# A change to a kernel

A Trainium2 kernel in raw Bass. Each change is traced through the code before it is run; then its result is given, and at the end why.

## The kernel

This version passes the check below. Lines that stand in the diff are not repeated here, as marked.

~~~python
from contextlib import ExitStack
import numpy as np
import concourse.bass as bass
from concourse import mybir
F32 = mybir.dt.float32
F32R = mybir.dt.float32r
I32 = mybir.dt.int32
ALU = mybir.AluOpType
ACT = mybir.ActivationFunctionType
P = 128
# ... lines 11 to 31 stand in the diff
    NB = B // BLOCK
    NM = NB * BATCHES
# ... lines 34 to 40 stand in the diff
        def bank(name):
# ... lines 42 to 49 stand in the diff
        small_sb = sb("small_sb", [KR, 2, CHUNKS, D])
# ... lines 51 to 61 stand in the diff
        b1_sb = sb("b1_sb", [P, N1])
        b2_sb = sb("b2_sb", [P, N2])
        h1 = sb("h1", [P, N1, BLOCK])
# ... lines 65 to 85 stand in the diff
        one_hot_ready = sem("one_hot_ready")
# ... lines 87 to 101 stand in the diff
        h2_ready = sem("h2_ready")
# ... lines 103 to 116 stand in the diff
            sp.dma_start(ids_sb[:], ids).then_inc(ids_in, 16)
            for k in range(LOOKED_UP):
                if k:
                    sp.dma_start(small_ids_sb[:, k, :],
                                 small_ids[:, k, :].to_broadcast([KR, B])).then_inc(small_ids_in[k], 16)
                if k >= 2:
                    sp.wait_ge(high_ready, (k - 1) * CHUNKS // 2)
                    sp.wait_ge(low_ready, (k - 1) * CHUNKS // 2)
                for c in range(0, CHUNKS, 2):
                    sp.dma_start(small_sb[:, k % 2, c:c + 2, :],
# ... lines 127 to 142 stand in the diff
        @block.gpsimd
        def _(pool):
            nc.gpsimd.memset(ident[:], 0.0).then_inc(ident_zeroed, 1)
            pool.wait_ge(ident_zeroed, 1)
            nc.gpsimd.affine_select(out=ident[:], in_=ident[:], compare_op=ALU.not_equal, fill=1.0, base=0,
# ... lines 148 to 163 stand in the diff
                        pool.wait_ge(transposed, (m - BATCHES) * FILLS + t // 2 + 1)
                    nc.gpsimd.indirect_dma_start(
                        rows[:, slot, :], None, table,
                        bass.IndirectOffsetOnAxis(ap=row_ids[:, m * GATHERS + t:m * GATHERS + t + 1], axis=0)).then_inc(gathered[slot], 16)
        @block.vector
# ... lines 169 to 175 stand in the diff
                if c == 0:
                    dve.wait_ge(small_ids_in[k], 16)
                if i >= RING:
                    dve.wait_ge(chunk_used, i - RING + 1)
                nc.vector.tensor_scalar(one_hot[:, i % RING, :], small_ids_sb[:, k, :], chunk_rows_sb[:, c:c + 1],
                                        None, ALU.is_equal).then_inc(one_hot_ready, 1)
                if i % 2 == 1:
                    dve.wait_ge(high_ready, (i + 1) // 2)
# ... lines 184 to 231 stand in the diff
            act.dma_start(chunk_rows_sb[:], chunk_rows).then_inc(chunk_rows_in, 16)
# ... lines 233 to 258 stand in the diff
                    nc.scalar.activation(h1[:, n, :], mlp_ps[n % 2][:, 0:BLOCK], ACT.Relu,
                                         bias=b1_sb[:, n:n + 1]).then_inc(h1_ready, 1)
            def relu2(b, banks):
                for n in range(N2):
                    act.wait_ge(l2_done, b * N2 + (n + 1))
                    nc.scalar.activation(h2[:, n, :], banks[n][:, 0:BLOCK], ACT.Relu,
                                         bias=b2_sb[:, n:n + 1]).then_inc(h2_ready, 1)
            def keep_y(b):
                act.wait_ge(l3_done, b + 1)
                nc.scalar.copy(y[:, bass.ds(b * BLOCK, BLOCK)], mlp_ps[0][0:1, 0:BLOCK]).then_inc(y_ready, 1)
            for k in range(LOOKED_UP):
                for c in range(0, CHUNKS, 2):
                    i = k * CHUNKS + c
                    if i >= RING:
                        act.wait_ge(chunk_used, i + 2 - RING)
                    act.wait_ge(small_in[k][c // 2], 16)
                    nc.scalar.copy(high[:, i % RING:i % RING + 2, :],
# ... lines 276 to 314 stand in the diff
            nc.scalar.copy(y[:, (NB - 1) * BLOCK:], mlp_ps[0][0:1, 0:BLOCK]).then_inc(y_ready, 1)
        @block.tensor
        def _(pe):
            def look_up(k):
                if k >= 2:
                    pe.wait_ge(found_kept, k - 1)
                for c in range(CHUNKS):
                    i = k * CHUNKS + c
                    pe.wait_ge(one_hot_ready, i + 1)
                    if c % 2 == 0:
                        pe.wait_ge(high_ready, i // 2 + 1)
                        pe.wait_ge(low_ready, i // 2 + 1)
                    for part in (high, low):
                        for d in range(DC):
                            last = nc.tensor.matmul(
# ... lines 330 to 346 stand in the diff
                    for c in range(DC):
                        at = (2 * c + t % 2) * P
# ... lines 349 to 373 stand in the diff
                for n in range(N2):
                    last = nc.tensor.matmul(banks[n][:, 0:BLOCK], w2_sb[:, k, n * P:(n + 1) * P],
                                            h1[:, k, :], start=(k == 0), stop=(k == N1 - 1))
# ... lines 377 to 385 stand in the diff
                    last = nc.tensor.matmul(mlp_ps[0][0:1, 0:BLOCK], w3_sb[:, k:k + 1], h2[:, k, :],
                                            start=(k == 0), stop=(k == N2 - 1))
# ... lines 388 to 426 stand in the diff
                layer1_chunk(NB - 1, n)
                if n:
                    layer2_part(NB - 1, n - 1, found_ps[0])
            layer2_part(NB - 1, N1 - 1, found_ps[0])
            layer3(NB - 1)
def kernel(**inputs):
    import concourse.bacc as bacc
    from concourse.bass_utils import run_bass_kernel_spmd
    a = {k: np.asarray(v) for k, v in inputs.items()}
    ids, dense = a["ids"], a["dense_ctx"]
    B, F = ids.shape
    nb, nm = B // BLOCK, B // SAMPLES
# ... lines 439 to 453 stand in the diff
    assert kr <= P and kr * chunks == n_rows and all(tables[f].shape[0] == n_rows for f in looked_up)
# ... lines 455 to 476 stand in the diff
        "w3": a["W_top3"].reshape(-1, P).T,
    }
    arrays = {k: np.ascontiguousarray(v) for k, v in arrays.items()}
    nc = bacc.Bacc("TRN2", target_bir_lowering=False, num_devices=1)
    args = [nc.dram_tensor(k, v.shape, mybir.dt.from_np(v.dtype), kind="ExternalInput").ap() for k, v in arrays.items()]
    args.append(nc.dram_tensor("out", (1, B), F32, kind="ExternalOutput").ap())
    build_tower(nc, *args)
    got = run_bass_kernel_spmd(nc, [arrays], core_ids=[0]).results[0]["out"]
    return got.reshape(B, 1)
~~~

## The check

Each version is built for the chip and then run in the instruction-level simulator with its race detector on. The run must end, and the outputs must be finite and agree with the reference within bounds. A version can fail by a data race, a semaphore race, a deadlock, NaN or inf, wrong values, a read of memory that it has not written, or a refusal by the build. The simulator fills memory that was never written with NaN and refuses most reads of bytes that still belong to an earlier tile.

## Change 1, to the kernel above

~~~diff
--- before.py
+++ after.py
@@ -11,21 +11,22 @@
 Q = 32
 QUADS = P // Q
 N_FIELDS = 32
-KEPT = 4
-WIDE = 2
-LOOKED_UP = KEPT - WIDE
+LOOKED_UP = 4
 GROUP = P // N_FIELDS
 BATCH = 8
+HALF = BATCH // 2
 SAMPLES = BATCH * GROUP
 BLOCK = 128
 BATCHES = BLOCK // SAMPLES
+UNIT = 2
 PER_GATHER = P // SAMPLES
-GATHERS = (N_FIELDS - KEPT) // PER_GATHER
+GATHERS = (N_FIELDS - LOOKED_UP) // PER_GATHER
 FILLS = (GATHERS + 1) // 2
 SLOTS = BATCHES * GATHERS
 JJ = N_FIELDS // QUADS
+ACT_SAMPLES = 1
 RING = 8
-def build_tower(nc, table, ids, small_tables, small_ids, chunk_rows, dense, w1, b1, w2, b2, w3, out):
+def build_tower(nc, table, ids, small_tables, small_ids, chunk_rows, dense, w1, w1d, b1, w2, b2, w3, out):
     D = table.shape[1]
     DC = D // P
     B = out.shape[1]
@@ -34,7 +35,8 @@
     H1, H2 = w1.shape[2], w2.shape[2]
     N1, N2 = H1 // P, H2 // P
     KR, CHUNKS = chunk_rows.shape
-    assert N_FIELDS == Q and GROUP == QUADS and DC == 2 and FILLS == BATCH // 2 and 1 <= WIDE <= 2 <= LOOKED_UP and CHUNKS % 2 == 0
+    assert N_FIELDS == Q and GROUP == QUADS and DC == 2 and CHUNKS % 2 == 0
+    assert FILLS == BATCH // 2 == LOOKED_UP and BATCHES == 2 * UNIT
     with ExitStack() as ctx:
         def sb(name, shape, dt=F32):
             return ctx.enter_context(nc.sbuf_tensor(name, shape, dt))
@@ -42,8 +44,8 @@
             return ctx.enter_context(nc.psum_tensor(name, [P, 512], F32))
         def sem(name):
             return ctx.enter_context(nc.semaphore(name))
-        ids_sb = sb("ids_sb", [P, 2, NM * GATHERS + NB * WIDE], I32)
-        row_ids = sb("row_ids", [P, NM * GATHERS + NB * WIDE], I32)
+        ids_sb = sb("ids_sb", [P, 2, NM * GATHERS], I32)
+        row_ids = sb("row_ids", [P, NM * GATHERS], I32)
         ident = sb("ident", [P, P])
         small_ids_sb = sb("small_ids_sb", [KR, LOOKED_UP, B], I32)
         chunk_rows_sb = sb("chunk_rows_sb", [KR, CHUNKS])
@@ -51,11 +53,13 @@
         high = sb("high", [KR, RING, D], F32R)
         low = sb("low", [KR, RING, D], F32R)
         one_hot = sb("one_hot", [KR, RING, B], F32R)
-        kept = sb("kept", [P, DC, B, KEPT])
-        wide_rows = sb("wide_rows", [P, WIDE, D])
+        kept = sb("kept", [P, DC, B, LOOKED_UP])
         rows = sb("rows", [P, SLOTS, D])
-        xt = sb("xt", [P, 2, DC, SAMPLES, N_FIELDS])
+        xt = sb("xt", [P, 2, DC, 2, SAMPLES, N_FIELDS], F32R)
+        squares = sb("squares", [P, 2, UNIT * BATCH, N_FIELDS])
         pairs = sb("pairs", [P, JJ, BLOCK])
+        dense_sb = sb("dense_sb", [dense.shape[0], B])
+        w1d_sb = sb("w1d_sb", [dense.shape[0], H1])
         w1_sb = sb("w1_sb", [P, JJ, H1])
         w2_sb = sb("w2_sb", [P, N1, H2])
         w3_sb = sb("w3_sb", [P, N2])
@@ -65,21 +69,18 @@
         h2 = sb("h2", [P, N2, BLOCK])
         y = sb("y", [1, B])
         xt_ps = [bank(f"xt_ps{n}") for n in range(2)]
-        dots_ps = [ctx.enter_context(nc.psum_tensor(f"dots_ps{n}", [P, BATCH, P], F32)) for n in range(2)]
-        found_ps = [[dots_ps[n][:, c * 4:(c + 1) * 4, :].rearrange("p g s -> p (g s)") for c in range(DC)]
+        dots_ps = [ctx.enter_context(nc.psum_tensor(f"dots_ps{n}", [P, HALF, 2, P], F32)) for n in range(2)]
+        found_ps = [[dots_ps[n][:, c * 2:(c + 1) * 2, :, :].rearrange("p g h s -> p (g h s)") for c in range(DC)]
                     for n in range(2)]
         mlp_ps = [bank(f"mlp_ps{n}") for n in range(2)]
-        wide_ps = mlp_ps[1]
         ids_in = sem("ids_in")
         small_in = [[sem(f"small_in{k}_{c}") for c in range(0, CHUNKS, 2)] for k in range(LOOKED_UP)]
         small_ids_in = [sem(f"small_ids_in{k}") for k in range(LOOKED_UP)]
         chunk_rows_in = sem("chunk_rows_in")
         weights_in = sem("weights_in")
         biases_in = sem("biases_in")
-        dense_in = sem("dense_in")
         ident_zeroed = sem("ident_zeroed")
         ident_set = sem("ident_set")
-        pairs_zeroed = sem("pairs_zeroed")
         ids_ready = sem("ids_ready")
         high_ready = sem("high_ready")
         low_ready = sem("low_ready")
@@ -87,15 +88,16 @@
         chunk_used = sem("chunk_used")
         found_kept = sem("found_kept")
         gathered = [sem(f"gathered{n}") for n in range(SLOTS)]
-        wide_gathered = [sem(f"wide_gathered{w}") for w in range(WIDE)]
-        wide_transposed = sem("wide_transposed")
-        wide_moved = sem("wide_moved")
         transposed = sem("transposed")
-        xt_moved = sem("xt_moved")
-        kept_placed = sem("kept_placed")
+        a_ready = sem("a_ready")
+        b_ready = sem("b_ready")
+        kept_a_ready = sem("kept_a_ready")
+        kept_b_ready = sem("kept_b_ready")
         dots_done = sem("dots_done")
-        dots_moved_dve = sem("dots_moved_dve")
-        dots_moved_act = sem("dots_moved_act")
+        aa_taken = sem("aa_taken")
+        dots_taken = sem("dots_taken")
+        moved_act = sem("moved_act")
+        moved_dve = sem("moved_dve")
         l1_done = sem("l1_done")
         h1_ready = sem("h1_ready")
         l2_done = sem("l2_done")
@@ -103,14 +105,24 @@
         l3_done = sem("l3_done")
         y_ready = sem("y_ready")
         stored = sem("stored")
-        dense_rows = [pairs[Q * q + Q - 1:Q * q + Q, :, :] for q in range(dense.shape[1])]
-        def dot_squares(n, samples):
-            for s in samples:
+        def earlier(b, n, by):
+            return (b, n - by) if n >= by else (b - 1, n - by + BATCHES)
+        def xt_fill(half, part, u):
+            fields = min(2, GATHERS - 2 * u) * PER_GATHER
+            at = 2 * PER_GATHER * u
+            return xt[:, half, :, part, :, at:at + fields].rearrange("d c s f -> d c f s"), fields
+        def fill_ps(u, fields):
+            return xt_ps[u % 2][:].rearrange("d (c f s) -> d c f s", c=DC, s=SAMPLES)[:, :, 0:fields, :]
+        def square(n, h, s, product):
+            at = (n % UNIT) * BATCH + h * HALF
+            return (squares[Q * s:Q * (s + 1), n // UNIT, at:at + HALF, :],
+                    dots_ps[h][Q * s:Q * (s + 1), :, product, Q * s:Q * (s + 1)])
+        def moves(unit, of):
+            for s in (range(ACT_SAMPLES), range(ACT_SAMPLES, GROUP))[of]:
                 for q in range(QUADS):
-                    col = s * Q + n * BATCH
-                    yield (pairs[Q * q:Q * q + Q - 1, :, col:col + BATCH],
-                           dots_ps[n % 2][Q * s:Q * s + Q - 1, :, Q * s + JJ * q:Q * s + JJ * (q + 1)]
-                           .rearrange("i g j -> i j g"))
+                    col = s * Q + unit * UNIT * BATCH
+                    yield (pairs[Q * q:Q * (q + 1), :, col:col + UNIT * BATCH],
+                           squares[Q * s:Q * (s + 1), unit, :, JJ * q:JJ * (q + 1)].rearrange("i g j -> i j g"))
         block = ctx.enter_context(nc.Block())
         @block.sync
         def _(sp):
@@ -127,16 +139,11 @@
                                  small_tables[k][:, c:c + 2, :]).then_inc(small_in[k][c // 2], 16)
             for to, source in ((b1_sb, b1), (b2_sb, b2), (w3_sb, w3)):
                 sp.dma_start(to[:], source).then_inc(biases_in, 16)
-            sp.wait_ge(pairs_zeroed, 1)
-            for q in range(len(dense_rows)):
-                sp.dma_start(dense_rows[q], dense[0, q]).then_inc(dense_in, 16)
             for j in range(JJ):
                 sp.dma_start(w1_sb[:, j, :], w1[:, j, :]).then_inc(weights_in, 16)
+            sp.dma_start(w1d_sb[:], w1d).then_inc(weights_in, 16)
             sp.dma_start(w2_sb[:], w2).then_inc(weights_in, 16)
-            with sp.Fori(1, NB) as b:
-                sp.wait_ge(l1_done, N1 * b)
-                for q in range(len(dense_rows)):
-                    sp.dma_start(dense_rows[q], dense[bass.ds(b, 1), q]).then_inc(dense_in, 16)
+            sp.dma_start(dense_sb[:], dense).then_inc(weights_in, 16)
             sp.wait_ge(y_ready, NB)
             sp.dma_start(out, y[:]).then_inc(stored, 16)
             sp.wait_ge(stored, 16)
@@ -148,16 +155,6 @@
                                     pattern=[[-1, P]], channel_multiplier=1).then_inc(ident_set, 1)
             pool.wait_ge(ids_ready, 1)
             for m in range(NM):
-                if m % BATCHES == 0:
-                    b = m // BATCHES
-                    if b:
-                        pool.wait_ge(wide_transposed, b)
-                    for w in range(WIDE):
-                        at = NM * GATHERS + b * WIDE + w
-                        nc.gpsimd.indirect_dma_start(
-                            wide_rows[:, w, :], None, table,
-                            bass.IndirectOffsetOnAxis(ap=row_ids[:, at:at + 1], axis=0)
-                        ).then_inc(wide_gathered[w], 16)
                 for t in range(GATHERS):
                     slot = m % BATCHES * GATHERS + t
                     if m >= BATCHES and t % 2 == 0:
@@ -169,7 +166,43 @@
         def _(dve):
             dve.wait_ge(ids_in, 16)
             nc.vector.tensor_tensor(row_ids[:], ids_sb[:, 0, :], ids_sb[:, 1, :], ALU.add).then_inc(ids_ready, 1)
-            nc.vector.memset(pairs[:], 0.0).then_inc(pairs_zeroed, 1)
+            def take_b(b, n, u):
+                dve.wait_ge(a_ready, b * BATCHES * FILLS + (n * FILLS + u + 1))
+                to, fields = xt_fill(n % 2, 1, u)
+                nc.vector.tensor_tensor(to, fill_ps(u, fields), xt_fill(n % 2, 0, u)[0],
+                                        ALU.subtract).then_inc(b_ready, 1)
+            def take_kept_b(b, n):
+                dve.wait_ge(kept_a_ready, b * BATCHES + (n + 1))
+                nc.vector.tensor_tensor(xt[:, n % 2, :, 1, :, N_FIELDS - LOOKED_UP:],
+                                        kept[:, :, bass.ds((b * BATCHES + n) * SAMPLES, SAMPLES), :],
+                                        xt[:, n % 2, :, 0, :, N_FIELDS - LOOKED_UP:],
+                                        ALU.subtract).then_inc(kept_b_ready, 1)
+            def take_dots(b, n, h):
+                dve.wait_ge(aa_taken, b * BATCHES * 2 + (2 * n + h + 1))
+                for s in range(GROUP):
+                    to, ab = square(n, h, s, 1)
+                    last = nc.vector.tensor_tensor(to, ab, to, ALU.add)
+                last.then_inc(dots_taken, 1)
+            def move(b, unit):
+                dve.wait_ge(dots_taken, b * BATCHES * 2 + (unit + 1) * UNIT * 2)
+                for to, source in moves(unit, 1):
+                    last = nc.vector.tensor_copy(to, source)
+                last.then_inc(moved_dve, 1)
+            def step(b, n, first):
+                if not (first and n < 2):
+                    take_dots(*earlier(b, n, 2), 1)
+                take_b(b, n, 0)
+                if n == BATCHES - 1:
+                    if not first:
+                        dve.wait_ge(l1_done, N1 * b)
+                    move(b, 0)
+                if n == 1 and not first:
+                    move(b - 1, 1)
+                take_b(b, n, 1)
+                take_dots(*earlier(b, n, 1), 0)
+                take_kept_b(b, n)
+                take_b(b, n, 2)
+                take_b(b, n, 3)
             dve.wait_ge(chunk_rows_in, 16)
             for i in range(LOOKED_UP * CHUNKS):
                 k, c = divmod(i, CHUNKS)
@@ -184,48 +217,19 @@
                     at = (i - 1) % RING
                     nc.vector.tensor_tensor(low[:, at:at + 2, :], small_sb[:, k % 2, c - 1:c + 1, :],
                                             high[:, at:at + 2, :], ALU.subtract).then_inc(low_ready, 1)
-            def place_kept(m, half):
-                nc.vector.tensor_copy(xt[:, half, :, :, N_FIELDS - KEPT:],
-                                      kept[:, :, bass.ds(m * SAMPLES, SAMPLES), :]).then_inc(kept_placed, 1)
-            def move_batch(n):
-                for to, source in dot_squares(n, range(GROUP // 2, GROUP)):
-                    last = nc.vector.tensor_copy(to, source)
-                last.then_inc(dots_moved_dve, 1)
-            def place_next(b):
-                dve.wait_ge(wide_moved, b + 2)
-                place_kept((b + 1) * BATCHES, 0)
-                dve.wait_ge(dots_done, (b + 1) * BATCHES)
-                place_kept((b + 1) * BATCHES + 1, 1)
-            dve.wait_ge(found_kept, LOOKED_UP)
-            dve.wait_ge(wide_moved, 1)
-            place_kept(0, 0)
-            place_kept(1, 1)
-            dve.wait_ge(pairs_zeroed, 1)
-            for n in range(BATCHES):
-                if n == BATCHES - 1:
-                    place_next(0)
-                dve.wait_ge(dots_done, n + 1)
-                if n < BATCHES - 2:
-                    place_kept(n + 2, n % 2)
-                move_batch(n)
-            with dve.Fori(1, NB - 1) as b:
+                if c == CHUNKS - 1 and k:
+                    take_b(0, 0, k - 1)
+            take_b(0, 0, FILLS - 1)
+            take_kept_b(0, 0)
+            for n in range(1, BATCHES):
+                step(0, n, True)
+            with dve.Fori(1, NB) as b:
                 for n in range(BATCHES):
-                    if n == BATCHES - 1:
-                        place_next(b)
-                    dve.wait_ge(dots_done, b * BATCHES + (n + 1))
-                    if n < BATCHES - 2:
-                        place_kept(b * BATCHES + (n + 2), n % 2)
-                    if n == 0:
-                        dve.wait_ge(l1_done, N1 * b)
-                    move_batch(n)
-            for n in range(BATCHES):
-                m = (NB - 1) * BATCHES + n
-                dve.wait_ge(dots_done, m + 1)
-                if n < BATCHES - 2:
-                    place_kept(m + 2, n % 2)
-                if n == 0:
-                    dve.wait_ge(l1_done, N1 * (NB - 1))
-                move_batch(n)
+                    step(b, n, False)
+            take_dots(NB - 1, BATCHES - 2, 1)
+            take_dots(NB - 1, BATCHES - 1, 0)
+            take_dots(NB - 1, BATCHES - 1, 1)
+            move(NB - 1, 1)
         @block.scalar
         def _(act):
             act.dma_start(small_ids_sb[:, 0, :], small_ids[:, 0, :].to_broadcast([KR, B])).then_inc(small_ids_in[0], 16)
@@ -233,26 +237,30 @@
             def keep_found(k):
                 act.wait_ge(chunk_used, (k + 1) * CHUNKS)
                 for c in range(DC):
-                    last = nc.scalar.copy(kept[:, c, :, WIDE + k], found_ps[k % 2][c])
+                    last = nc.scalar.copy(kept[:, c, :, k], found_ps[k % 2][c])
                 last.then_inc(found_kept, 1)
-            def move_xt(b, n, u):
-                fields = min(2, GATHERS - 2 * u) * PER_GATHER
-                at = 2 * PER_GATHER * u
+            def take_a(b, n, u):
                 act.wait_ge(transposed, b * BATCHES * FILLS + (n * FILLS + u + 1))
-                nc.scalar.copy(
-                    xt[:, n % 2, :, :, at:at + fields].rearrange("d c s f -> d c f s"),
-                    xt_ps[u % 2][:].rearrange("d (c f s) -> d c f s", c=DC, s=SAMPLES)[:, :, 0:fields, :]
-                ).then_inc(xt_moved, 1)
-            def move_wide(b):
-                act.wait_ge(wide_transposed, b + 1)
-                nc.scalar.copy(
-                    kept[:, :, bass.ds(b * BLOCK, BLOCK), 0:WIDE].rearrange("d c s w -> d c w s"),
-                    wide_ps[:].rearrange("d (c w s) -> d c w s", c=DC, s=BLOCK)[:, :, 0:WIDE, :]
-                ).then_inc(wide_moved, 1)
-            def move_batch(n):
-                for to, source in dot_squares(n, range(GROUP // 2)):
+                to, fields = xt_fill(n % 2, 0, u)
+                nc.scalar.copy(to, fill_ps(u, fields)).then_inc(a_ready, 1)
+            def take_aa(b, n, h, first):
+                act.wait_ge(dots_done, b * BATCHES * 2 + (2 * n + h + 1))
+                if h == 0 and n % UNIT == 0 and not first:
+                    act.wait_ge(moved_dve, 2 * b + (n // UNIT - 1))
+                for s in range(GROUP):
+                    to, aa = square(n, h, s, 0)
+                    last = nc.scalar.mul(to, aa, 0.5)
+                last.then_inc(aa_taken, 1)
+            def take_kept_a(b, n):
+                nc.scalar.copy(xt[:, n % 2, :, 0, :, N_FIELDS - LOOKED_UP:],
+                               kept[:, :, bass.ds((b * BATCHES + n) * SAMPLES, SAMPLES), :]
+                               ).then_inc(kept_a_ready, 1)
+            def move(unit, part):
+                todo = list(moves(unit, 0))
+                for to, source in todo[part * len(todo) // 2:(part + 1) * len(todo) // 2]:
                     last = nc.scalar.copy(to, source)
-                last.then_inc(dots_moved_act, 1)
+                if part:
+                    last.then_inc(moved_act, 1)
             def relu1(b):
                 for n in range(N1):
                     act.wait_ge(l1_done, b * N1 + (n + 1))
@@ -276,39 +284,44 @@
                                    small_sb[:, k % 2, c:c + 2, :]).then_inc(high_ready, 1)
                 if k:
                     keep_found(k - 1)
-                    if k == 1:
-                        move_wide(0)
-                    move_xt(0, 0, k - 1)
+                    take_a(0, 0, k - 1)
             keep_found(LOOKED_UP - 1)
-            for u in range(LOOKED_UP - 1, FILLS):
-                move_xt(0, 0, u)
+            take_a(0, 0, FILLS - 1)
+            act.wait_ge(found_kept, LOOKED_UP)
+            take_kept_a(0, 0)
             act.wait_ge(biases_in, 48)
-            act.wait_ge(pairs_zeroed, 1)
+            def step(b, n, first):
+                unit = 0 if n == BATCHES - 1 else 1 if n == 1 and not first else None
+                if not (first and n < 2):
+                    take_aa(*earlier(b, n, 2), 1, first)
+                take_a(b, n, 0)
+                if unit is not None:
+                    act.wait_ge(dots_taken, b * BATCHES * 2 + 2 * (n - 1))
+                    move(unit, 0)
+                if n == 2 and not first:
+                    relu1(b - 1)
+                take_a(b, n, 1)
+                if unit is not None:
+                    move(unit, 1)
+                take_aa(*earlier(b, n, 1), 0, first)
+                if n == 2 and not first:
+                    relu2(b - 1, mlp_ps)
+                take_kept_a(b, n)
+                take_a(b, n, 2)
+                if n == 2 and not first:
+                    keep_y(b - 1)
+                take_a(b, n, 3)
             for n in range(1, BATCHES):
-                for u in range(FILLS):
-                    if u == 0 and n >= 2:
-                        act.wait_ge(dots_done, n - 1)
-                    move_xt(0, n, u)
-                    if u == 0 and n >= 2:
-                        move_batch(n - 2)
+                step(0, n, True)
             with act.Fori(1, NB) as b:
-                move_wide(b)
                 for n in range(BATCHES):
-                    for u in range(FILLS):
-                        if u == 0:
-                            act.wait_ge(dots_done, b * BATCHES + (n - 1))
-                        move_xt(b, n, u)
-                        if u == 0:
-                            move_batch((n - 2) % BATCHES)
-                        if n == 1 and u == 1:
-                            relu1(b - 1)
-                        if n == 1 and u == 2:
-                            relu2(b - 1, mlp_ps)
-                        if n == 1 and u == 3:
-                            keep_y(b - 1)
-            for n in (BATCHES - 2, BATCHES - 1):
-                act.wait_ge(dots_done, (NB - 1) * BATCHES + n + 1)
-                move_batch(n)
+                    step(b, n, False)
+            take_aa(NB - 1, BATCHES - 2, 1, False)
+            take_aa(NB - 1, BATCHES - 1, 0, False)
+            take_aa(NB - 1, BATCHES - 1, 1, False)
+            act.wait_ge(dots_taken, NB * BATCHES * 2)
+            move(1, 0)
+            move(1, 1)
             relu1(NB - 1)
             relu2(NB - 1, found_ps[0])
             act.wait_ge(l3_done, NB)
@@ -330,17 +343,9 @@
                                 found_ps[k % 2][d], part[:, i % RING, d * P:(d + 1) * P], one_hot[:, i % RING, :],
                                 start=(c == 0 and part is high), stop=(c == CHUNKS - 1 and part is low))
                     last.then_inc(chunk_used, 1)
-            def fill_wide(b):
-                for w in range(WIDE):
-                    pe.wait_ge(wide_gathered[w], 16 * (b + 1))
-                    for c in range(DC):
-                        at = (2 * c + w) * P
-                        last = nc.tensor.transpose(wide_ps[:, at:at + P], wide_rows[:, w, c * P:(c + 1) * P],
-                                                   ident[:])
-                last.then_inc(wide_transposed, 1)
             def fill(b, n, u):
                 if not (isinstance(b, int) and b == 0 and n == 0 and u < 2):
-                    pe.wait_ge(xt_moved, b * BATCHES * FILLS + (n * FILLS + u - 1))
+                    pe.wait_ge(b_ready, b * BATCHES * FILLS + (n * FILLS + u - 1))
                 for t in range(2 * u, min(2 * u + 2, GATHERS)):
                     slot = n * GATHERS + t
                     pe.wait_ge(gathered[slot], 16 * (b + 1))
@@ -349,25 +354,28 @@
                         last = nc.tensor.transpose(xt_ps[u % 2][:, at:at + P],
                                                    rows[:, slot, c * P:(c + 1) * P], ident[:])
                 last.then_inc(transposed, 1)
-            def dots(b, n, u):
+            def dots(b, n, u, first):
+                h = u // 2
                 if u == 0:
-                    pe.wait_ge(xt_moved, b * BATCHES * FILLS + (n + 1) * FILLS)
-                    pe.wait_ge(kept_placed, b * BATCHES + (n + 1))
-                    if not (isinstance(b, int) and b == 0 and n < 2):
-                        pe.wait_ge(dots_moved_dve, b * BATCHES + (n - 1))
-                        pe.wait_ge(dots_moved_act, b * BATCHES + (n - 1))
+                    pe.wait_ge(b_ready, b * BATCHES * FILLS + (n + 1) * FILLS)
+                    pe.wait_ge(kept_b_ready, b * BATCHES + (n + 1))
+                if u % 2 == 0 and not (first and n == 0):
+                    pe.wait_ge(dots_taken, b * BATCHES * 2 + (2 * n + h - 1))
                 for g in range(2 * u, 2 * u + 2):
                     for c in range(DC):
-                        x = xt[:, n % 2, c, g * GROUP:(g + 1) * GROUP, :].rearrange("d s f -> d (s f)")
-                        last = nc.tensor.matmul(dots_ps[n % 2][:, g, :], x, x, start=(c == 0), stop=(c == DC - 1))
-                if u == FILLS - 1:
+                        x = xt[:, n % 2, c, :, g * GROUP:(g + 1) * GROUP, :].rearrange("d h s f -> d h (s f)")
+                        last = nc.tensor.matmul(dots_ps[h][:, g % HALF, :, :], x[:, 0, :], x,
+                                                start=(c == 0), stop=(c == DC - 1))
+                if u % 2 == 1:
                     last.then_inc(dots_done, 1)
             def layer1_chunk(b, n):
                 if n >= 2:
                     pe.wait_ge(h1_ready, b * N1 + (n - 1))
                 for j in range(JJ):
-                    last = nc.tensor.matmul(mlp_ps[n % 2][:, 0:BLOCK], w1_sb[:, j, n * P:(n + 1) * P],
-                                            pairs[:, j, :], start=(j == 0), stop=(j == JJ - 1))
+                    nc.tensor.matmul(mlp_ps[n % 2][:, 0:BLOCK], w1_sb[:, j, n * P:(n + 1) * P],
+                                     pairs[:, j, :], start=(j == 0), stop=False)
+                last = nc.tensor.matmul(mlp_ps[n % 2][:, 0:BLOCK], w1d_sb[:, n * P:(n + 1) * P],
+                                        dense_sb[:, bass.ds(b * BLOCK, BLOCK)], start=False, stop=True)
                 last.then_inc(l1_done, 1)
             def layer2_part(b, k, banks):
                 pe.wait_ge(h1_ready, b * N1 + (k + 1))
@@ -377,9 +385,8 @@
                     if k == N1 - 1:
                         last.then_inc(l2_done, 1)
             def pairs_complete(b):
-                pe.wait_ge(dots_moved_dve, BATCHES * (b + 1))
-                pe.wait_ge(dots_moved_act, BATCHES * (b + 1))
-                pe.wait_ge(dense_in, 16 * len(dense_rows) * (b + 1))
+                pe.wait_ge(moved_dve, 2 * (b + 1))
+                pe.wait_ge(moved_act, 2 * (b + 1))
             def layer3(b):
                 for k in range(N2):
                     pe.wait_ge(h2_ready, N2 * b + (k + 1))
@@ -388,39 +395,32 @@
                 last.then_inc(l3_done, 1)
             pe.wait_ge(ident_set, 1)
             for u in range(FILLS):
-                if u < LOOKED_UP:
-                    look_up(u)
-                if u == 0:
-                    fill_wide(0)
+                look_up(u)
                 fill(0, 0, u)
             pe.wait_ge(found_kept, LOOKED_UP)
             for n in range(1, BATCHES):
                 for u in range(FILLS):
                     fill(0, n, u)
-                    dots(0, n - 1, u)
-            pe.wait_ge(weights_in, 16 * (JJ + 1))
+                    dots(0, n - 1, u, True)
+            pe.wait_ge(weights_in, 16 * (JJ + 3))
             pe.wait_ge(biases_in, 48)
             with pe.Fori(1, NB) as b:
-                fill_wide(b)
-                for u in range(FILLS):
-                    fill(b, 0, u)
-                    dots(b - 1, BATCHES - 1, u)
-                for n in range(1, BATCHES):
+                for n in range(BATCHES):
                     for u in range(FILLS):
                         fill(b, n, u)
-                        dots(b, n - 1, u)
-                        if n == 1 and u == 1:
+                        dots(*earlier(b, n, 1), u, False)
+                        if n == 2 and u == 0:
                             pairs_complete(b - 1)
                             for k in range(N1):
                                 layer1_chunk(b - 1, k)
-                        if n == 1 and u == 2:
+                        if n == 2 and u == 1:
                             pe.wait_ge(h1_ready, N1 * b)
                             for k in range(N1):
                                 layer2_part(b - 1, k, mlp_ps)
-                        if n == 1 and u == 3:
+                        if n == 2 and u == 2:
                             layer3(b - 1)
             for u in range(FILLS):
-                dots(NB - 1, BATCHES - 1, u)
+                dots(NB - 1, BATCHES - 1, u, False)
             pe.wait_ge(y_ready, NB - 1)
             pairs_complete(NB - 1)
             for n in range(N1):
@@ -439,15 +439,12 @@
     tables = [a[f"tbl_{f}"] for f in range(F)]
     by_size = sorted(range(F), key=lambda f: -tables[f].shape[0])
     order = sorted(by_size[:F - LOOKED_UP]) + sorted(by_size[F - LOOKED_UP:])
-    gathered, wide, looked_up = order[:F - KEPT], order[F - KEPT:F - LOOKED_UP], order[F - LOOKED_UP:]
-    joined = gathered + wide
+    gathered, looked_up = order[:F - LOOKED_UP], order[F - LOOKED_UP:]
     samples = np.arange(B).reshape(nb, GROUP, B // nb // GROUP).transpose(0, 2, 1).reshape(nm, SAMPLES)
     ids_m = ids[samples]
     per_gather = ids_m[:, :, gathered].reshape(nm, SAMPLES, GATHERS, PER_GATHER).transpose(3, 1, 0, 2)
-    first_row = np.cumsum([0] + [tables[f].shape[0] for f in joined[:-1]]).astype(np.int32)
-    base = np.repeat(first_row[:len(gathered)].reshape(GATHERS, PER_GATHER).T, SAMPLES, axis=0)
-    wide_ids = ids_m[:, :, wide].reshape(nb, BLOCK, WIDE).transpose(1, 0, 2)
-    wide_base = first_row[len(gathered):]
+    first_row = np.cumsum([0] + [tables[f].shape[0] for f in gathered[:-1]]).astype(np.int32)
+    base = np.repeat(first_row.reshape(GATHERS, PER_GATHER).T, SAMPLES, axis=0)
     chunks = 8
     n_rows = tables[looked_up[0]].shape[0]
     kr = n_rows // chunks
@@ -455,22 +452,20 @@
     W1 = a["W_top1"]
     H1 = W1.shape[1]
     row_of = np.zeros((F, F), np.int64)
-    row_of[np.triu_indices(F, k=1)] = np.arange(F * (F - 1) // 2)
-    row_of += row_of.T
     iu, ju = np.triu_indices(F, k=1)
+    row_of[iu, ju] = row_of[ju, iu] = np.arange(len(iu))
+    i, j = np.nonzero(1 - np.eye(F, dtype=np.int64))
     w1 = np.zeros((QUADS, Q, JJ, H1), W1.dtype)
-    w1[ju // JJ, iu, ju % JJ] = W1[row_of[np.array(order)[iu], np.array(order)[ju]]]
-    nd = dense.shape[1]
-    w1[np.arange(nd) // JJ, Q - 1, np.arange(nd) % JJ] = W1[len(iu):]
+    w1[j // JJ, i, j % JJ] = W1[row_of[np.array(order)[i], np.array(order)[j]]]
     arrays = {
-        "table": np.concatenate([tables[f] for f in joined], axis=0),
-        "ids": np.stack([np.concatenate([per_gather.reshape(P, -1), wide_ids.reshape(P, -1)], axis=1),
-                         np.concatenate([np.tile(base, (1, nm)), np.tile(wide_base, (P, nb))], axis=1)], axis=1),
+        "table": np.concatenate([tables[f] for f in gathered], axis=0),
+        "ids": np.stack([per_gather.reshape(P, -1), np.tile(base, (1, nm))], axis=1),
         "small_tables": np.stack([tables[f].reshape(kr, chunks, -1) for f in looked_up]),
         "small_ids": ids_m[:, :, looked_up].reshape(B, LOOKED_UP).T[None],
         "chunk_rows": np.arange(n_rows, dtype=np.float32).reshape(kr, chunks),
-        "dense": dense.reshape(nb, BLOCK, nd // JJ, JJ).transpose(0, 2, 3, 1),
+        "dense": dense.T,
         "w1": w1.reshape(P, JJ, H1),
+        "w1d": W1[len(iu):],
         "b1": a["b_top1"].reshape(-1, P).T,
         "w2": a["W_top2"].reshape(H1 // P, P, -1).transpose(1, 0, 2),
         "b2": a["b_top2"].reshape(-1, P).T,
~~~

### Trace

1. Hunks in order.
- Constants: `LOOKED_UP` 4, `HALF` 4, `UNIT` 2, `GATHERS` 7, `FILLS` 4, `SLOTS` 28, `JJ` 8.
- SBUF: `xt` becomes F32R with two parts; `squares`, `dense_sb`, `w1d_sb` are new; `wide_rows` goes.
- PSUM: `dots_ps[h]` is now `[P, 4, 2, 128]`, indexed by half-batch.
- Semaphores: `a_ready`, `b_ready`, `kept_a_ready`, `kept_b_ready`, `aa_taken`, `dots_taken`, `moved_act`, `moved_dve` are new; the wide ones, `dense_in`, `pairs_zeroed`, `xt_moved`, `kept_placed`, `dots_moved_dve` and `dots_moved_act` go.
- SP: dense rows are loaded once. Pool: wide gathers removed.
- DVE and ACT: new `step` schedules. PE: `dots` writes two products, and `layer1_chunk` adds a dense matmul.
- Host: `w1` holds both (i,j) and (j,i); `w1d` and `dense.T` are new.

2. PSUM. `xt_ps` takes 2 banks, `dots_ps` 2 × 4·2·128·4 B = 2 × 4 KiB = 4 banks, `mlp_ps` 2: eight in all. `found_ps[n][c]` covers 2·2·128 = 512 columns, one bank. One dots matmul writes 256 columns. Do groups sharing a bank erase each other? Each g runs c=0 with start and c=1 before the next g starts, so no partial sum is open.

3. Arithmetic. A is x rounded to F32R, B = x − A. ACT stores 0.5·AA and DVE adds AB, giving S. S_ij + S_ji = AA + AB_ij + AB_ji, lacking only BB. `w1[j // JJ, i, j % JJ]` is filled for every i≠j and zero on the diagonal; `pairs` at partition 32q+i, slice jj, holds S[i, 8q+jj]. The product is counted properly. Column is 32s + 16·unit + 8·(n%2) + 4h + g, that is 32s + 8n + g, which matches `samples`. `dense.T` is in natural sample order, the same column order.

4. Operands. `xt_fill` gives `[P, 2, 8, 32]`, and `[P, 2, 4, 32]` for u=3 at field 24; the kept fields are 28..31. Three free dims meet the three 3-D patterns the Trainium skill gives `tensor_tensor`, the partition count being separate. `take_b` has one PSUM input and `take_dots` has one, within the one-PSUM-input limit the skill states. `take_kept_b` has both SBUF inputs at partition 0. Mixed F32/F32R subtraction has the form already used for `low`. Matmul stationary is 128 contiguous columns, moving is 2×128.

5. Prologue: can PE, ACT and DVE block each other? PE runs `look_up(u)`, `fill(0,0,u)`. `fill(0,0,2)` needs `b_ready` 1, from DVE after i=15, which needs `a_ready` 1, from ACT after `keep_found(0)`, needing `transposed` 1 from fill 0. That fill precedes lookup 1. The next turn: `fill(0,0,3)` needs `b_ready` 2, after i=23, from `a_ready` 2, from `transposed` 2. `look_up(3)` needs `found_kept` 2, set by ACT in k=2. At k=3 DVE's one-hots reach 32 before it waits for `a_ready` 3. No cycle. All four `kept` fields are written before `act.wait_ge(found_kept, LOOKED_UP)`.

6. Is `xt_ps` refilled early? Fill number F waits `b_ready` ≥ F−1, the count after fill F−2 was taken by DVE, which itself followed ACT. ACT and DVE therefore never read the same bank together.

7. Is `xt[n%2]` overwritten under a matmul? Before `take_a(b,n,0)` ACT runs `take_aa` for (n−2, h=1), waiting `dots_done` ≥ 8b+2n−2, all of n−2. For b=1, n=0 this is 6, batch 2's last; `xt[0]` is free. Those dots had waited `b_ready` and `kept_b_ready`, so DVE's reads and writes are covered too.

8. `dots_ps[h]` reuse. `dots(b,n)` waits `dots_taken` ≥ 8b+2n+h−1. For (0,1,0) that is 1, for (0,1,1) 2, for (1,0,0) 7, for (1,0,1) 8: each is the count after (previous n, same h). DVE reads only after `aa_taken` 2n+h+1. ACT and DVE both issue in order (0,0),(0,1),(1,0),(1,1)..., so counts name the right half. Both queues are strict FIFO, and each count sits on the last instruction of its group.

9. `squares` reuse. Writing unit 0 of b waits `moved_dve` ≥ 2b−1, unit 1 waits ≥ 2b; DVE raises it to 2b−1 by `move(b-1, 0)` and to 2b by `move(b-1, 1)`. ACT's own move of those units comes earlier in its queue (step 3, and step 1 before `take_aa`), and the `dots_done` wait in `take_aa` covers it, by way of a later `a_ready` of ACT and DVE's `b_ready`, which PE's dots wait for. Its reads wait `dots_taken` 8b+4 or 8b, the complete unit. DVE's own read-after-write has a wait as well.

10. `pairs` reuse. DVE's `move(b,0)` waits `l1_done` N1·b. ACT has no such line in `step` at n=3: is it open? At n=2 it ran `relu1(b-1)`, whose last wait is `l1_done` N1·b. Closed. Unit 1 is moved a step group later. With s=0 on ACT and s=1..3 on DVE, all 128 columns and all 32-partition groups are written, so removing the memset leaves no gap.

11. Loop at b=1, the MLP. Step 1: ACT waits `dots_taken` 8, DVE supplies it first thing after ACT's `aa_taken` 8; `moved_dve` and `moved_act` reach 2. PE at n=2,u=0 waits both at 2, then runs layer 1; ACT has passed `take_a(1,2,0)` and enters `relu1`. PE's next fill feeds `take_a(1,2,1)`; dots u=1 gives `dots_done` 11, which `take_aa(1,1,0)` needs before `relu2`; layer 2 was already issuable. Fill 2 needs `b_ready` 25 from `take_b(1,2,0)`, available. Dots u=2 needs `dots_taken` 10, from DVE's start of step 2. Layer 3 waits `h2_ready`, produced by `relu2`; ACT's `take_a(1,2,2)` needs fill 2, issued before layer 3. No cycle.

12. `mlp_ps[0]` in the next block: could layer 1 overwrite it before `keep_y`? `pairs_complete` waits `moved_act` from step 1 of the later block, behind `keep_y` in ACT's queue. The tail has `pe.wait_ge(y_ready, NB - 1)`.

13. Tail. Dots (NB−1,3) need `dots_taken` 8(NB−1)+5 and +6, supplied by DVE's step 3 and first tail call. ACT waits 8·NB, then moves; DVE's last move follows. Layer 2 into `found_ps[0]` comes after all halves are taken.

14. Loads. `weights_in`: 8 + `w1d` + `w2` + `dense` = 11 = JJ+3. Dense K is `dense.shape[0]` on both operands.

15. Space. 512-column `found_ps` fixes B=512. Growth is about 16 KiB `xt`, 4 KiB `squares`, 4 KiB `small_ids_sb`, 2 KiB `dense_sb` and 4·H1 B, less 2 KiB `wide_rows`. H1 is not printed, so no total can be formed.

16. Host. The assert now requires the four smallest tables to be of equal size; their sizes are not printed. `small_sb` reuse for k≥2 waits `high_ready` and `low_ready` at (k−1)·4, right for both k=2 and k=3.

17. No fault was found. The riskiest new access is ACT's write into `pairs` at step 3, closed by `act.wait_ge(l1_done, b * N1 + (n + 1))`. What remains is unprinted table sizes and H1. The forecast is a pass.

Verdict before the run: it passes the check (chance of passing: 85 in 100).

### Result

The version passed the check.

## Why change 1 passed

A near version was refused by the build:

~~~text
AssertionError: scalar_tensor_tensor: in0 and in1 cannot both be in PSUM; an instruction reads at most one non-scalar input from PSUM (copy one to SBUF first)
  line 160, in build_tower: @block.vector
  line 223, in _: step(0, n, True)
  line 200, in step: take_dots(*earlier(b, n, 1), 0)
  line 180, in take_dots: last = nc.vector.scalar_tensor_tensor(
~~~

From that version to this one (the hunks that bear on the fault; 4 others are left out):

~~~diff
--- before.py
+++ after.py
@@ -95,4 +95,5 @@
         kept_b_ready = sem("kept_b_ready")
         dots_done = sem("dots_done")
+        aa_taken = sem("aa_taken")
         dots_taken = sem("dots_taken")
         moved_act = sem("moved_act")
@@ -113,6 +114,10 @@
         def fill_ps(u, fields):
             return xt_ps[u % 2][:].rearrange("d (c f s) -> d c f s", c=DC, s=SAMPLES)[:, :, 0:fields, :]
+        def square(n, h, s, product):
+            at = (n % UNIT) * BATCH + h * HALF
+            return (squares[Q * s:Q * (s + 1), n // UNIT, at:at + HALF, :],
+                    dots_ps[h][Q * s:Q * (s + 1), :, product, Q * s:Q * (s + 1)])
         def moves(unit, of):
-            for s in range(of * GROUP // 2, (of + 1) * GROUP // 2):
+            for s in (range(ACT_SAMPLES), range(ACT_SAMPLES, GROUP))[of]:
                 for q in range(QUADS):
                     col = s * Q + unit * UNIT * BATCH
@@ -174,11 +179,8 @@
                                         ALU.subtract).then_inc(kept_b_ready, 1)
             def take_dots(b, n, h):
-                dve.wait_ge(dots_done, b * BATCHES * 2 + (2 * n + h + 1))
-                at = (n % UNIT) * BATCH + h * HALF
+                dve.wait_ge(aa_taken, b * BATCHES * 2 + (2 * n + h + 1))
                 for s in range(GROUP):
-                    ps = dots_ps[h][Q * s:Q * (s + 1), :, :, Q * s:Q * (s + 1)]
-                    last = nc.vector.scalar_tensor_tensor(
-                        squares[Q * s:Q * (s + 1), n // UNIT, at:at + HALF, :],
-                        ps[:, :, 0, :], 0.5, ps[:, :, 1, :], ALU.mult, ALU.add)
+                    to, ab = square(n, h, s, 1)
+                    last = nc.vector.tensor_tensor(to, ab, to, ALU.add)
                 last.then_inc(dots_taken, 1)
             def move(b, unit):
@@ -242,4 +244,12 @@
                 to, fields = xt_fill(n % 2, 0, u)
                 nc.scalar.copy(to, fill_ps(u, fields)).then_inc(a_ready, 1)
+            def take_aa(b, n, h, first):
+                act.wait_ge(dots_done, b * BATCHES * 2 + (2 * n + h + 1))
+                if h == 0 and n % UNIT == 0 and not first:
+                    act.wait_ge(moved_dve, 2 * b + (n // UNIT - 1))
+                for s in range(GROUP):
+                    to, aa = square(n, h, s, 0)
+                    last = nc.scalar.mul(to, aa, 0.5)
+                last.then_inc(aa_taken, 1)
             def take_kept_a(b, n):
                 nc.scalar.copy(xt[:, n % 2, :, 0, :, N_FIELDS - LOOKED_UP:],
@@ -284,5 +294,5 @@
                 unit = 0 if n == BATCHES - 1 else 1 if n == 1 and not first else None
                 if not (first and n < 2):
-                    act.wait_ge(dots_done, b * BATCHES * 2 + 2 * (n - 1))
+                    take_aa(*earlier(b, n, 2), 1, first)
                 take_a(b, n, 0)
                 if unit is not None:
@@ -294,4 +304,5 @@
                 if unit is not None:
                     move(unit, 1)
+                take_aa(*earlier(b, n, 1), 0, first)
                 if n == 2 and not first:
                     relu2(b - 1, mlp_ps)
@@ -306,4 +317,7 @@
                 for n in range(BATCHES):
                     step(b, n, False)
+            take_aa(NB - 1, BATCHES - 2, 1, False)
+            take_aa(NB - 1, BATCHES - 1, 0, False)
+            take_aa(NB - 1, BATCHES - 1, 1, False)
             act.wait_ge(dots_taken, NB * BATCHES * 2)
             move(1, 0)
~~~

The easiest place to break was the evacuation of `dots_ps[h]`, which holds both products AA and AB. The near version read both in one VectorE instruction, `ps[:, :, 0, :], 0.5, ps[:, :, 1, :]`, and the message names it: "in0 and in1 cannot both be in PSUM". This rule comes from the message, and the Trainium skill's PSUM page agrees: a VectorE instruction takes at most one tensor input from PSUM, and a second is read as zeros with no error. By that page the near form on a chip would lose the AB correction silently (not run).

Here `nc.scalar.mul(to, aa, 0.5)` first puts half of AA into `squares`, in SBUF. Then `nc.vector.tensor_tensor(to, ab, to, ALU.add)` has one PSUM input and one SBUF input, both starting at partition 32s.

The split adds a handoff. `aa_taken` sits on ACT's last `mul`, and DVE waits for 2n+h+1 within the block before reading `dots_ps[h]` (two banks) and `squares`. PE reuses the half only after `dots_taken`, and ACT rewrites a `squares` unit only after `moved_dve` reaches 2b−1 or 2b. At b=1 those are 1 and 2, which `move(0, 0)` and `move(0, 1)` supply.

The trace in hindsight. The forecast was right. Step 4 decided it by counting one PSUM input in `take_dots`; steps 8 and 9 closed the handoff that the split needs. Recounted: `dots_taken` 7 and 8 for the dots of b=1, n=0; `b_ready` 25 for its fill 2 of n=2; `dots_done` 11; `weights_in` 11 DMAs; 16 KiB of growth in `xt`. Steps 15 and 16 left open the SBUF total, with H1 not printed, and the equal table sizes. The pass settles both for these inputs. Step 10's coverage of `pairs` and step 3's dropped BB term are also borne out within the check's bounds.

To carry over. When a matmul result is split into two products that are combined while leaving PSUM, count the PSUM tensor inputs of each VectorE instruction. If one product goes through SBUF by way of ScalarE, trace the new semaphore and the reuse of the SBUF buffer.
